# Two gated cross-attention layers with routed expert MLPs on 32 tiles

A Trainium2 kernel in raw Bass, and a series of changes to it. Each change is traced through the code, then its result is given.

Four passes run one after another over 32 tiles of `x_all`, taken as eight groups of four: single-head gated cross-attention, eight ReLU experts with top-two routing, 16-head gated cross-attention, and a SiLU expert pass with sigmoid routing. On each engine `pipeline` calls `step` with up to three groups in flight, the first two and last two steps outside the `Fori` loop. PE does the products and transposes, ACT and DVE evacuate PSUM, Pool clears buffers and helps with layer norms, and SP moves data. Scratch tensors of a pass come from `sb`, and `above` keeps `kb0` off the words of the expert buffers, because `pool_clear` clears `kb[0]` ahead of the third pass. Semaphore counts, most of them computed by `Group.at` and `Group.pair`, order all of it.

## The inputs

The reference program's inputs, by name, type and shape:

~~~text
x: float32 [32, 128, 128]
ctx_1024: float32 [32, 77, 128]
mask_SxS2_bk1: bool [128, 77]
g_xattn: float32 [2]
g_ffn: float32 [2]
L0_xattn_w_q: float32 [128, 128]
L0_xattn_w_k: float32 [128, 128]
L0_xattn_w_v: float32 [128, 128]
L0_ffn_Wg: float32 [128, 8]
L0_ffn_W1: float32 [8, 128, 256]
L0_ffn_b1: float32 [8, 256]
L0_ffn_W2: float32 [8, 256, 128]
L0_ffn_b2: float32 [8, 128]
L1_xattn_wq: float32 [128, 128]
L1_xattn_bq: float32 [128]
L1_xattn_wk: float32 [128, 128]
L1_xattn_bk: float32 [128]
L1_xattn_wv: float32 [128, 128]
L1_xattn_bv: float32 [128]
L1_xattn_wo: float32 [128, 128]
L1_xattn_bo: float32 [128]
L1_ffn_W_gate_router: float32 [128, 8]
L1_ffn_expert_bias: float32 [8]
L1_ffn_Wg: float32 [8, 128, 96]
L1_ffn_Wu: float32 [8, 128, 96]
L1_ffn_Wd: float32 [8, 96, 128]
L1_ffn_Wg_s: float32 [128, 96]
L1_ffn_Wu_s: float32 [128, 96]
L1_ffn_Wd_s: float32 [96, 128]
~~~

## The kernel

This version passes the check below. Parts that the changes do not touch are left out, as marked.

~~~python
from contextlib import ExitStack
import concourse.bass as bass
from concourse import mybir
F32 = mybir.dt.float32
F32R = mybir.dt.float32r
BF16 = mybir.dt.bfloat16
F16 = mybir.dt.float16
U8 = mybir.dt.uint8
ALU = mybir.AluOpType
ACT = mybir.ActivationFunctionType
AX = mybir.AxisListType
P = 128
D = 128
NB = 32
TG = 4
NG = NB // TG
GT = TG * P
S2 = 77
SK = 78
GK = TG * SK
E = 8
HC = 2
F1 = 96
FC = 7
NH = 16
DH = 8
HQ = 4
NC4 = NH // HQ
LAG = 3
VW = 10
EPS = 1e-5
EPS_ROUTE = 1e-20
MASK_FILL = -998244352.0
TAKEN = -3.0e38
KS = 3 * HQ * DH
# ... lines 36 to 38 left out
    def at(self, n, k):
        return n * self.c + k if self.i is None else self.i * (2 * n) + (n * self.c + k)
    def pair(self, n, k):
        return n * (self.c // 2) + k if self.i is None else self.i * n + (n * (self.c // 2) + k)
    def tiles(self):
        return bass.ds(self.at(TG, 0), TG)
# ... lines 45 to 48 left out
def pipeline(eng, step, after_first=None):
    step(Group(None, 0), None, None)
    if after_first:
        after_first()
    step(Group(None, 1), Group(None, 0), None)
    with eng.Fori(0, (NG - 2) // 2) as i:
        step(Group(i, 2), Group(i, 1), Group(i, 0))
        step(Group(i, 3), Group(i, 2), Group(i, 1))
    step(None, Group(None, NG - 1), Group(None, NG - 2))
    step(None, None, Group(None, NG - 1))
# ... lines 59 to 71 left out
WIDTH = dict(wg0=P, b2=P, sel0=E * P, w1=E * HC * P, w2=E * HC * P, wq=P, wg1=P, sel1=FC * P,
             wgu=2 * FC * P, wd=FC * P)
WCOL, NW = {}, 0
# ... lines 75 to 77 left out
WPIECE = NW // NG
assert WPIECE * NG == NW and WCOL["wg0"][1] <= WPIECE
def flamingo_kernel(nc, x, ctxT, mask, gates, ident_in, rank_in, weights, wq0, wk0, wv0T,
# ... lines 81 to 83 left out
    def sb(name, shape, dt=F32):
        return scope[0].enter_context(nc.sbuf_tensor(name, shape, dt))
# ... lines 86 to 89 left out
    def sem(name):
        return ctx.enter_context(nc.semaphore(name))
    with ctx:
        psum = ctx.enter_context(nc.psum_tensor("psum", [P, 8, 512], F32))
# ... lines 94 to 146 left out
        ROUTE_BUFS = ("val", "pick", "tmp", "first", "second", "sig", "wt")
# ... lines 148 to 185 left out
        class LayerNorm:
# ... lines 187 to 197 left out
            def dve_stats(self, v, g):
# ... lines 199 to 201 left out
                for t in range(TG):
                    ins = v.bn_stats(st[:, p, t, :], x_all[:, g.tile(t), :])
# ... lines 204 to 214 left out
            def dve_norm(self, v, g):
# ... lines 216 to 218 left out
                for t in range(TG):
                    ins = v.tensor_scalar(xo[:, p, t, :], x_all[:, g.tile(t), :], m[:, p, t, 0:1],
# ... lines 221 to 237 left out
            def act_high(self, a, g):
                a.wait_ge(self.t_ready, g.at(1, 1))
                if self.split:
                    o = xh[:, g.cols(1), :]
                    a.activation(o, self.bank.rearrange("p (a c) -> p a c", a=1), ACT.Copy).then_inc(self.hi_done, 1)
                else:
                    a.activation(self.dst[:, g.parity, :], self.bank, ACT.Copy).then_inc(self.hi_done, 1)
            def dve_low(self, v, g):
                v.wait_ge(self.hi_done, g.at(1, 1))
                v.tensor_tensor(xl[:, g.cols(1), :], self.bank.rearrange("p (a c) -> p a c", a=1),
                                xh[:, g.cols(1), :].bitcast(F32), ALU.subtract).then_inc(self.lo_done, 1)
        class RouterLogits:
# ... lines 250 to 255 left out
            def pe_product(self, pe, g):
# ... lines 257 to 260 left out
                pe.matmul(o, self.wh, l, start=False, stop=False)
                pe.matmul(o, self.wl, h, start=False, stop=True).then_inc(self.lt_ready, 1)
            def act_copy(self, a, g):
                a.wait_ge(self.lt_ready, g.at(1, 1))
                a.activation(lt_s[:, g.parity, :], self.lt_bank, ACT.Copy).then_inc(self.lt_copied, 1)
            def pe_transpose(self, pe, g):
                pe.wait_ge(self.lt_copied, g.at(1, 1))
# ... lines 268 to 271 left out
            def dve_copy(self, v, g):
                v.wait_ge(self.lg_ready, g.at(1, 1))
                v.tensor_copy(logits[:, g.tiles(), :],
                              self.lg_bank.rearrange("p (t e) -> p t e", t=TG)[:, :, 0:E]).then_inc(self.lg_copied, 1)
        def product3(pe, o, wh, wl, h, l, start=True, stop=True):
            pe.matmul(o, wh, h, start=start, stop=False)
            pe.matmul(o, wh, l, start=False, stop=False)
# ... lines 279 to 295 left out
        def act_setup(a):
            a.wait_ge(s_first, 16 * len(first))
            a.activation(tg[:], gate_in[:], ACT.Tanh).then_inc(s_tanh, 1)
            a.wait_ge(s_m0, 1)
            a.activation(w_m0[:], bank[0][:, 0:P], ACT.Copy).then_inc(s_m0e, 1)
            a.wait_ge(s_dvec, 1)
        act_parts.append(act_setup)
        def pe_setup(pe):
            pe.wait_ge(s_first, 16 * len(first))
            pe.matmul(bank[0][:, 0:P], w_wk0[:], w_wq0[:], start=True, stop=True).then_inc(s_m0, 1)
            pe.wait_ge(s_m0e, 1)
        pe_parts.append(pe_setup)
# ... lines 308 to 322 left out
        def act_setup_late(a):
            a.wait_ge(s_m0, 2)
            a.activation(bo_all[:], M1[0:1, 0:P], ACT.Copy).then_inc(s_m0e, 1)
        def pe_setup_late(pe):
            pe.wait_ge(s_dve_setup, 1)
            pe.matmul(M1[0:1, 0:P], bv1[:], wo1[:], start=True, stop=False)
            pe.matmul(M1[0:1, 0:P], ones_row[:, 0:1], bo1[:], start=False, stop=True).then_inc(s_m0, 1)
            pe.wait_ge(s_m0e, 2)
        def act_split(a_, a):
            a_.wait_ge(s_dma[a.parity], a.pair(16, 16))
            a_.activation(w_hi[:, a.cols(WPIECE)], stage[:, a.parity, :], ACT.Copy).then_inc(s_split_hi, 1)
        def pool_split(q, a):
            q.wait_ge(s_split_hi, a.at(1, 1))
# ... lines 336 to 347 left out
        A = with_a
# ... lines 349 to 360 left out
        def sp_a(sp):
            for g in range(NG):
# ... lines 363 to 372 left out
                if g >= 2:
                    sp.wait_ge(s_split, g - 1)
                sp.dma_start(stage[:, g % 2, :], weights[:, g * WPIECE:(g + 1) * WPIECE]).then_inc(s_dma[g % 2], 16)
        sp_parts.append(sp_a)
        def pool_a(q):
            def step(a, m, t):
                if t:
                    ln1.pool_rstd(q, t)
                if a:
                    ln0.pool_rstd(q, a)
                    pool_split(q, a)
            pipeline(q, step)
        pool_parts.append(pool_a)
        def pe_a(pe):
            def step(a, m, t):
# ... lines 388 to 397 left out
                if a:
# ... lines 399 to 401 left out
                    if not first:
                        pe.wait_ge(a_k_done, a.at(1, 0))
                        pe.wait_ge(a_v_done, a.at(1, 0))
                        pe.wait_ge(ln0.hi_done, a.at(1, 0))
                    pe.matmul(bank[1][:, 0:GK], w_m0[:], ctxg[:, p, :], start=True, stop=True).then_inc(a_k_ready, 1)
                    for b in range(TG):
                        ins = pe.matmul(bank[2][0:S2, b * P:(b + 1) * P], ctxg[:, p, b * SK:b * SK + S2],
# ... lines 409 to 439 left out
        def act_a(a_):
            def step(a, m, t):
                if a:
                    p = a.parity
                    a_.wait_ge(a_k_ready, a.at(1, 1))
                    a_.activation(A["k0"][:, p, :], bank[1][:, 0:GK], ACT.Copy).then_inc(a_k_done, 1)
                    a_.wait_ge(a_v_ready, a.at(1, 1))
                    a_.activation(A["v0"][:, p, :], bank[2][0:S2, :], ACT.Copy).then_inc(a_v_done, 1)
                if m:
                    p = m.parity
                    a_.wait_ge(a_sub, m.at(1, 1))
                    a_.activation(A["pr"][:, p, :, :], A["sm"][:, p, :, :], ACT.Exp,
                                  bias=zero_col[:, 0:1], scale=float(D) ** -0.5).then_inc(a_exp, 1)
                    a_.wait_ge(a_pt_ready, m.at(1, 1))
                    a_.activation(A["pt"][:, p, :], bank[4][0:S2, :], ACT.Copy).then_inc(a_pt_done, 1)
                if a:
                    act_split(a_, a)
                if t:
                    ln1.act_high(a_, t)
                if a:
                    ln0.act_high(a_, a)
                if t:
                    lg0.act_copy(a_, t)
                    if not m:
                        Route(0, HEAD, rt_tail).act_ratio(a_)
            pipeline(a_, step)
        act_parts.append(act_a)
        def dve_a(v):
            route = Route(0, HEAD, route_buffers(stage[:].rearrange("p a c -> p (a c)")))
            def step(a, m, t):
                if t:
                    p = t.parity
                    v.wait_ge(a_o_ready, t.at(1, 1))
                    for b in range(TG):
                        ins = v.scalar_tensor_tensor(
                            out=x_all[:, t.tile(b), :], in0=bank[5][:, b * P:(b + 1) * P].rearrange("p (a c) -> p a c", a=1),
                            scalar=A["rg"][:, p, b:b + 1], in1=x_all[:, t.tile(b), :], op0=ALU.mult, op1=ALU.add)
# ... lines 477 to 479 left out
                    if not m:
                        v.wait_ge(s_split, NG)
                        v.wait_ge(s_small, 16 * len(small))
                        v.wait_ge(lg0.lg_copied, NG - 1)
                        route.first(v)
                if m:
# ... lines 486 to 490 left out
                    v.tensor_tensor(A["sm"][:, p, :, :], s,
                                    A["mx"][:, p, :].unsqueeze(2).broadcast_to([P, TG, S2]), ALU.subtract).then_inc(a_sub, 1)
                if a:
                    wait_apart(v, s_x[a.parity], a.pair(16, 16))
# ... lines 495 to 503 left out
                if m:
# ... lines 505 to 509 left out
                    if m.i is None and m.c == 0:
                        v.wait_ge(s_tanh, 1)
                    v.tensor_scalar(A["rg"][:, p, :], A["ri"][:, p, :], tg[:, 0:1], None, ALU.mult).then_inc(a_rg, 1)
                    v.wait_ge(a_rg, m.at(1, 1))
                if t:
# ... lines 515 to 520 left out
        HEAD, TAIL = slice(0, NB - TG), slice(NB - TG, NB)
# ... lines 522 to 525 left out
        class Route:
# ... lines 527 to 531 left out
            def link(self, v, ins):
                Route.links += 1
                ins.then_inc(s_rchain, 1)
                v.wait_ge(s_rchain, Route.links)
            def bc(self, t):
                return t.unsqueeze(2).broadcast_to([P, self.n, E])
            def pick(self, v, values, best, onehot):
# ... lines 539 to 548 left out
            def act_ratio(self, a):
                Route.asks += 1
                a.wait_ge(s_ract, Route.asks)
                a.activation(self.r1["e"], self.r1["d"], ACT.Exp, bias=zero_col[:, 0:1]).then_inc(s_re, 1)
            def first(self, v):
                rt, r1, link = self.rt, self.r1, self.link
                if self.layer == 0:
# ... lines 556 to 564 left out
                self.pick(v, self.values, r1["m"], rt["first"][:])
            def second(self, v):
                rt, r1 = self.rt, self.r1
                self.link(v, v.scalar_tensor_tensor(out=rt["wt"][:], in0=rt["first"][:], scalar=TAKEN,
                                                    in1=self.values, op0=ALU.mult, op1=ALU.add))
                self.pick(v, rt["wt"][:], r1["m2"], rt["second"][:])
                if self.layer == 0:
                    v.tensor_tensor(r1["d"], r1["m2"], r1["m"], ALU.subtract).then_inc(s_ract, 1)
            def weights(self, v):
                rt, r1, link, bc = self.rt, self.r1, self.link, self.bc
                if self.layer == 0:
# ... lines 576 to 594 left out
                v.tensor_tensor(sc_l[:, self.tiles, :], rt["pick"][:], sc_h[:, self.tiles, :].bitcast(F32),
                                ALU.subtract).then_inc(s_route, 1)
                v.wait_ge(s_route, Route.rounds)
            def all(self, v):
                self.first(v)
                self.second(v)
                self.weights(v)
        new_scope()
        B = dict(hr=sb("b_hr", [P, 2, HC, GT]), hs=sb("b_hs", [P, 2, HC, GT]),
                 hh=sb("b_hh", [P, 2, HC, GT], F32R), hl=sb("b_hl", [P, 2, HC, GT], F32R),
                 y=sb("b_y", [P, 2, GT]))
        class ExpertPass:
            def __init__(self, name, n, y):
# ... lines 608 to 621 left out
                self.res = sem(f"{name}_residual_done")
            def first(self, g):
                return g.i is None and g.c == 0
            def before(self, eng, s, g, k, back):
                if g.i is None and self.n * g.c + k - back < 0:
                    return
                eng.wait_ge(s, g.at(self.n, k - back + 1))
            def prev(self, m, t, k, back=1):
                return (m, k - back) if k >= back else (t, self.n + k - back)
            def dve_place(self, v, a):
                p = a.parity
                if not (a.i is None and a.c < 2):
                    v.wait_ge(self.st_ready, a.at(1, -1))
                v.tensor_copy(ss[:, p, :, 0:E], sc_h[:, a.tiles(), :].bitcast(F32))
                v.tensor_copy(ss[:, p, :, 32:32 + E], sc_l[:, a.tiles(), :].bitcast(F32)).then_inc(self.ss_ready, 1)
# ... lines 637 to 641 left out
            def act_place(self, a_, a, misc):
                a_.wait_ge(self.st_ready, a.at(1, 1))
                a_.activation(st[:, a.parity, :], misc, ACT.Copy).then_inc(self.st_done, 1)
            def act_high(self, a_, g, k):
                self.before(a_, self.scaled, g, k, 0)
                self.before(a_, self.used, g, k, 2)
                q = (self.n * g.c + k) % 2
                a_.activation(*self.high(q), ACT.Copy).then_inc(self.hi_done, 1)
            def dve_low(self, v, g, k):
                self.before(v, self.hi_done, g, k, 0)
# ... lines 652 to 654 left out
            def act_y(self, a_, t, ybank):
                a_.wait_ge(self.used, t.at(self.n, self.n))
                a_.activation(self.y[:, t.parity, :], ybank, ACT.Copy).then_inc(self.y_done, 1)
            def pe_y(self, pe, t, misc):
                pe.wait_ge(self.y_done, t.at(1, 1))
# ... lines 660 to 662 left out
            def dve_residual(self, v, t, misc):
                v.wait_ge(self.yt_ready, t.at(1, 1))
                xt = x_all[:, t.tiles(), :]
                v.tensor_tensor(xt, misc.rearrange("p (b c) -> p b c", b=TG), xt, ALU.add).then_inc(self.res, 1)
                wait_apart(v, self.res, t.at(1, 1))
        Z, SBC, Y, MISC = [bank[0:2], bank[2:4]], [bank[4], bank[5]], bank[6], bank[7]
# ... lines 669 to 676 left out
        def pe_b(pe):
            pe.wait_ge(s_split, NG)
            pe.wait_ge(ln1.lo_done, NG)
            def up(g, e):
                q = e % 2
# ... lines 682 to 689 left out
                xb.before(pe, xb.scaled, g, e, 2)
                pe.matmul(SBC[q], sel0[:, e, :], st[:, g.parity, :], start=True, stop=True).then_inc(xb.bc_ready, 1)
            def down(g, e):
                q = e % 2
# ... lines 694 to 711 left out
            def step(a, m, t):
                for e in range(E if m else LAG):
                    if m:
                        up(m, e)
                    if m and e == 4 and t:
                        y_back(a, t)
                    g, k = xb.prev(m, t, e, LAG)
                    if g:
                        down(g, k)
                    if t and not m and e < 2:
                        c_prepare["pe"](pe, e)
                    if m and e == 2 and a:
                        place(a)
                    if m and e == 7 and t:
                        ln2.pe_transpose(pe, t)
                if not m:
                    if a:
                        place(a)
                    if t:
                        y_back(a, t)
                        c_prepare["pe"](pe, 2)
                        ln2.pe_transpose(pe, t)
# ... lines 734 to 744 left out
            def step(a, m, t):
                if m:
                    for e in range(E):
                        if e == LAG and t:
                            xb.act_y(a_, t, Y)
                        relu(m, e)
                        g, k = xb.prev(m, t, e)
                        if g:
                            xb.act_high(a_, g, k)
                        if e == 3 and a:
                            xb.act_place(a_, a, MISC)
                        if e == 7 and t:
                            ln2.act_high(a_, t)
                else:
                    if a:
                        xb.act_place(a_, a, MISC)
                    if t:
                        xb.act_high(a_, t, E - 1)
                        c_prepare["act"](a_, 0)
                        xb.act_y(a_, t, Y)
                        c_prepare["act"](a_, 1, 2)
                        ln2.act_high(a_, t)
            pipeline(a_, step, lambda: tail.act_ratio(a_))
        act_parts.append(act_b)
        def dve_b(v):
            tail = Route(0, TAIL, rt_tail)
            def route_last():
                v.wait_ge(lg0.lg_copied, NG)
                tail.all(v)
            v.wait_ge(s_pool, 2)
            def scale(g, e):
# ... lines 776 to 779 left out
                v.tensor_tensor(Bb["hs"][:, q, :, :], Bb["hr"][:, q, :, :],
                                SBC[q].unsqueeze(1).broadcast_to([P, HC, GT]), ALU.mult).then_inc(xb.scaled, 1)
            def low(g, k):
                xb.before(v, xb.used, g, k, 2)
                xb.dve_low(v, g, k)
            def step(a, m, t):
                if m:
                    for e in range(E):
                        scale(m, e)
                        g, k = xb.prev(m, t, e)
                        if g:
                            low(g, k)
                        if e == 0 and a:
                            xb.dve_place(v, a)
                        if e == 4 and t:
                            xb.dve_residual(v, t, MISC)
                            ln2.dve_stats(v, t)
                        if e == 5 and t:
                            ln2.dve_norm(v, t)
                        if e == 7 and t:
                            ln2.dve_low(v, t)
                else:
                    if a:
                        xb.dve_place(v, a)
                    if t:
                        low(t, E - 1)
                        c_prepare["dve"](v, 0)
                        xb.dve_residual(v, t, MISC)
                        ln2.dve_stats(v, t)
                        c_prepare["dve"](v, 1)
                        ln2.dve_norm(v, t)
                        ln2.dve_low(v, t)
                        dve_setup_late(v)
# ... lines 813 to 815 left out
            def step(a, m, t):
                if t:
                    ln2.pool_rstd(q, t)
# ... lines 819 to 821 left out
        NU = 2
        NQ = TG * NC4
        NHALF = NQ // 2
        VC = DH + 1
        w1_0 = WCOL["w1"][0]
        s0, s1_ = WCOL["sel0"][0], WCOL["sel1"][0]
        qhl = w_hi[:, s0:s0 + 2 * GT].rearrange("p (a t) -> p a t", a=2)
        khl = w_lo[:, s1_:s1_ + 2 * GK].rearrange("p (a t) -> p a t", a=2)
        qs = w_hi[:, w1_0:w1_0 + 2 * NC4 * GT].rearrange("p (a c t) -> p a c t", a=2, c=NC4)
        q_dram = nc.dram_tensor("c_q_spread", [2, P, 2, GT], F32).ap()
        k_dram = nc.dram_tensor("c_k_spread", [2, P, 2, GK], F32).ap()
        sm1 = sb("c_sm", [P, 2, 2 * HQ, S2])
        pf1 = sb("c_pf", [P, 2, 2 * HQ, S2])
        pt = sb("c_pt", [S2, NC4, HQ * P])
        o_t = sb("c_o_t", [P, NC4 * P])
        on = sb("c_on", [P, TG, D])
        ot = sb("c_ot", [P, GT])
        oi = sb("c_oi", [P, NH])
        mx1 = sb("c_mx", [P, 2, 2 * HQ])
        v4 = sb("c_v4", [S2, 2, TG, NH, VC])
        above = sb("c_above_b_buffers", [P, 2048])
        kb0 = sb("c_kb0", [P, NC4, HQ, TG, SK], F32R)
        kb1 = w_lo[:, s0:s0 + TG * NC4 * GK].rearrange("p (c j b k) -> p c j b k", c=NC4, j=HQ, b=TG)
        kb = (kb0[:], kb1)
        c_ctx = [sem("c_ctx_loaded0"), sem("c_ctx_loaded1")]
        u_ready, u_act, u_read = sem("c_prep_ready"), sem("c_prep_high"), sem("c_prep_read")
        v_ready, v_copied = sem("c_values_ready"), sem("c_values_copied")
        k_spread = [sem("c_keys_spread0"), sem("c_keys_spread1")]
        q_spread = [sem("c_queries_spread0"), sem("c_queries_spread1")]
        qk_in = [sem("c_heads_placed0"), sem("c_heads_placed1")]
        kb_zero, pv_zero = sem("c_keys_cleared"), sem("c_pv_cleared")
        s1_ready, s1_max, s1_sub, s1_exp = sem("c_scores"), sem("c_max"), sem("c_shifted"), sem("c_exp")
        t1_ready, pt_done, pv_used = sem("c_probs_t"), sem("c_probs_copied"), sem("c_pv")
        o_read, ob_ready, o_inv, o_done = sem("c_out_read"), sem("c_out_back"), sem("c_out_inverse"), sem("c_out_normed")
        ot_ready, ot_done = sem("c_out_transposed"), sem("c_out_t_copied")
        wo_ready, c_res = sem("c_projected"), sem("c_residual_done")
        M1, PV, OB = bank[6], bank[4], bank[7]
        def prep_bank(a, u):
            return bank[(0, 1, 0)[u]] if a.i is None and a.c == 0 else bank[5]
        ln3 = LayerNorm("c_ln", M1, (stats, mv, vpe, rstd, xn))
        lg1 = RouterLogits("c_router", ln3, wg1h, wg1l, M1, M1)
        def before(eng, s, n, g, k, back=0, wait=None):
            if g.i is None and n * g.c + k - back < 0:
                return
            if wait:
                wait(eng, s, g.at(n, k - back + 1))
            else:
                eng.wait_ge(s, g.at(n, k - back + 1))
        def lagged(m, t, k):
            return (m, k) if k >= 0 else (t, NQ + k)
        def route_buffers_c():
            return route_buffers(sm1[:].rearrange("p a h k -> p (a h k)"), ctxg[:].rearrange("p a k -> p (a k)"))
        def sp_c(sp):
            def load_context(a):
                if a.i is None and a.c < 2:
                    sp.wait_ge(a_v_ready, NG)
                before(sp, v_ready, 1, a, 0, 2)
                sp.dma_start(ctxg[:, a.parity, :], ctxT[:, a.cols(GK)]).then_inc(c_ctx[a.parity], 16)
            def spread_keys(a):
                p = a.parity
                before(sp, u_read, NU, a, 0)
                sp.dma_start(k_dram[p], khl.bitcast(F32)).then_inc(k_spread[p], 16)
            def place_keys(a):
                p = a.parity
                if a.i is None and a.c < 2:
                    sp.wait_ge(kb_zero, a.c + 1)
                sp.wait_ge(k_spread[p], a.pair(16, 16))
                for s, part in enumerate((0, 1, 0)):
                    for j in range(HQ):
                        r = 32 * s + DH * j
                        src = k_dram[p, :, part, :].rearrange("(c j d) k -> j d c k", c=NC4, j=HQ)[j]
                        sp.dma_start(kb[p][r:r + DH, :, j, :, :].rearrange("d c b k -> d c (b k)").bitcast(F32), src).then_inc(qk_in[p], 16)
            def spread_queries(a):
                p = a.parity
                before(sp, u_read, NU, a, 1)
                sp.dma_start(q_dram[p], qhl.bitcast(F32)).then_inc(q_spread[p], 16)
            def place_queries(a):
                p = a.parity
                sp.wait_ge(q_spread[p], a.pair(16, 16))
                if a.i is None and a.c == 0:
                    sp.wait_ge(xb.used, NG * E)
                for s, part in enumerate((0, 0, 1)):
                    src = q_dram[p, :, part, :].rearrange("(c r) t -> r c t", c=NC4)
                    sp.dma_start(qs[32 * s:32 * s + 32, p, :, :].bitcast(F32), src).then_inc(qk_in[p], 16)
            def step(a, m, t):
                if a:
                    load_context(a)
                    spread_keys(a)
                    place_keys(a)
                    spread_queries(a)
                    place_queries(a)
            pipeline(sp, step)
        sp_parts.append(sp_c)
        def pe_c(pe, early_only=False):
            def prepare(a, u):
                o = prep_bank(a, u)
                if u == 0:
                    before(pe, v_copied, 1, a, 0, 1)
                    pe.wait_ge(c_ctx[a.parity], a.pair(16, 16))
                    ins = pe.matmul(o[:, 0:GK], wk1[:], ctxg[:, a.parity, :], start=True, stop=True)
                else:
# ... lines 923 to 933 left out
            def scores(m, h):
                b = h // 2
                before(pe, s1_sub, NHALF, m, h, 1)
                if h == 0:
                    pe.wait_ge(qk_in[m.parity], m.pair(240, 240))
                    if m.i is None and m.c == 0:
                        pe.wait_ge(v_copied, 1)
                for k in range(2):
                    c = (h % 2) * 2 + k
                    o = bank[k][:, 0:GK]
                    pe.matmul(o, ident_bf[:], mask_bf[:].unsqueeze(1).broadcast_to([P, HQ, SK]), start=True, stop=False)
                    ins = pe.matmul(o, qs[0:KS, m.parity, c, b * P:(b + 1) * P],
                                    kb[m.parity][0:KS, c, :, b, :], start=False, stop=True)
                ins.then_inc(s1_ready, 1)
            def transpose(g, q):
                h = q // 2
                before(pe, s1_exp, NHALF, g, h)
                before(pe, pt_done, NQ, g, q, 2)
                for j in range(HQ):
                    ins = pe.transpose(bank[2 + q % 2][0:S2, j * P:(j + 1) * P],
                                       pf1[:, h % 2, (q % 2) * HQ + j, :], ident[:])
                ins.then_inc(t1_ready, 1)
            def values(g, k):
                b = k // 2
                before(pe, pt_done, NQ, g, 2 * k + 1)
                if k % 2 == 0:
                    before(pe, o_read, TG, g, b, 1)
                    if b == 0:
                        pe.wait_ge(v_copied, g.at(1, 1))
                        if g.i is None and g.c == 0:
                            pe.wait_ge(pv_zero, 2)
                for c in (2 * (k % 2), 2 * (k % 2) + 1):
                    for j in range(HQ):
                        ins = pe.matmul(PV[32 * j:32 * j + VC, c * P:(c + 1) * P], v4[:, g.parity, b, c * HQ + j, :],
                                        pt[:, c, j * P:(j + 1) * P], start=True, stop=True)
                ins.then_inc(pv_used, 1)
            def out_back(g, b):
                before(pe, o_read, TG, g, b)
                before(pe, o_done, TG, g, b, 1)
                for c in range(NC4):
                    ins = pe.transpose(OB[:, c * P:(c + 1) * P], o_t[:, c * P:(c + 1) * P], ident[:])
                ins.then_inc(ob_ready, 1)
            def turn_out(t):
                pe.wait_ge(o_done, t.at(TG, TG))
                for b in range(TG):
                    ins = pe.transpose(M1[:, b * P:(b + 1) * P], on[:, b, :], ident[:])
                ins.then_inc(ot_ready, 1)
            def project(t):
                pe.wait_ge(ot_done, t.at(1, 1))
                pe.matmul(M1.rearrange("p (b d) -> p b d", b=TG), ones_row[:],
                          bo_all[:].unsqueeze(1).broadcast_to([1, TG, D]), start=True, stop=False)
                for b in range(TG):
# ... lines 986 to 988 left out
            def early(*units):
                for u in units:
                    if u == 0:
                        pe.wait_ge(xb.z_read, NG * E)
                    if u < NU:
                        prepare(Group(None, 0), u)
# ... lines 995 to 998 left out
            def step(a, m, t):
                for i in range(NQ):
                    g, q = lagged(m, t, i - 10)
                    if g and q % NC4 == 0:
                        out_back(g, q // NC4)
                    g, q = lagged(m, t, i - 5)
                    if g and q % 2 == 1:
                        values(g, q // 2)
                    if t and i == 8:
                        turn_out(t)
                    g, q = lagged(m, t, i - 3)
                    if g:
                        transpose(g, q)
                    if m and i % 2 == 1 and i < NQ - 1:
                        scores(m, (i + 1) // 2)
                    if a and i == NQ - 1:
                        scores(a, 0)
                    if a and m and i in (0, 3):
                        prepare(a, i // 3)
                    if a and m and i == 6:
                        prepare_values(a)
                    if t and i == 9:
                        project(t)
                    if t and i == 13:
                        ln3.pe_transpose(pe, t)
                    if t and i == 14:
                        lg1.pe_product(pe, t)
                    if t and i == 15:
                        lg1.pe_transpose(pe, t)
            pe.wait_ge(ln2.lo_done, NG)
            pe_setup_late(pe)
            pipeline(pe, step)
        pe_parts.append(pe_c)
        def act_c(a_, early_only=False):
            def prepare(a, u):
                w = (GK, GT)[u]
                before(a_, u_ready, NU, a, u)
                a_.activation((khl, qhl)[u][:, 0, :], prep_bank(a, u)[:, 0:w], ACT.Identity,
                              bias=(bk1, bq1)[u][:, 0:1]).then_inc(u_act, 1)
            def prepare_values(a):
                before(a_, v_ready, 1, a, 0)
                before(a_, pv_used, NHALF, a, NHALF - 1, 2 * NHALF)
                a_.activation(v4[:, a.parity, :, :, 0:DH],
                              prep_bank(a, 2)[0:S2, :].rearrange("p (b h d) -> p b h d", b=TG, h=NH),
                              ACT.Copy).then_inc(v_copied, 1)
            def copy(g, q):
                before(a_, t1_ready, NQ, g, q)
                before(a_, pv_used, NHALF, g, q // 2, 2)
                a_.activation(pt[:, q % NC4, :], bank[2 + q % 2][0:S2, :], ACT.Copy).then_inc(pt_done, 1)
            def exp(m, h):
                before(a_, s1_sub, NHALF, m, h)
                before(a_, t1_ready, NQ, m, 2 * h + 1, 4)
                a_.activation(pf1[:, h % 2, :, :], sm1[:, h % 2, :, :], ACT.Exp, bias=zero_col[:, 0:1],
                              scale=exp_scale[:, 0:1]).then_inc(s1_exp, 1)
            def early(*units):
                for u in units:
                    if u < NU:
# ... lines 1056 to 1060 left out
            def step(a, m, t):
                if t and not m:
                    a_.wait_ge(lg1.lg_copied, NG - 1)
                    Route(1, HEAD, route_buffers_c()).act_sigmoid(a_)
                for i in range(NQ):
                    if m and i % 2 == 1:
                        exp(m, i // 2)
                    if t and i == 8:
                        a_.wait_ge(ot_ready, t.at(1, 1))
                        a_.activation(ot[:], M1, ACT.Copy).then_inc(ot_done, 1)
                    g, q = lagged(m, t, i - 3)
                    if g:
                        copy(g, q)
                    if a and m and i in (1, 4):
                        prepare(a, i // 3)
                    if a and m and i == 7:
                        prepare_values(a)
                    if t and i == 13:
                        ln3.act_high(a_, t)
                    if t and i == 15:
                        lg1.act_copy(a_, t)
# ... lines 1082 to 1084 left out
        def dve_c(v, early_only=False):
# ... lines 1086 to 1096 left out
                before(v, s1_ready, NHALF, m, h)
                s, mm = scores_of(h)
                v.tensor_reduce(mm, s, AX.X, ALU.max).then_inc(s1_max, 1)
            def shift(m, h):
                before(v, s1_exp, NHALF, m, h, 2)
                before(v, s1_max, NHALF, m, h)
                s, mm = scores_of(h)
                v.tensor_tensor(sm1[:, h % 2, :, :].rearrange("p (k j) s -> p k j s", k=2), s,
                                mm.unsqueeze(3).broadcast_to([P, 2, HQ, S2]), ALU.subtract).then_inc(s1_sub, 1)
            def out_copy(g, b):
                before(v, pv_used, NHALF, g, 2 * b + 1)
                before(v, ob_ready, TG, g, b, 1)
                v.tensor_copy(o_t[:], PV).then_inc(o_read, 1)
            def back():
                return OB.rearrange("p (h w) -> p h w", h=NH)
            def invert(g, b):
                before(v, ob_ready, TG, g, b)
                v.reciprocal(oi[:], back()[:, :, DH]).then_inc(o_inv, 1)
            def divide(g, b):
                before(v, o_inv, TG, g, b)
                v.tensor_tensor(on[:, b, :].rearrange("p (h d) -> p h d", h=NH), back()[:, :, 0:DH],
                                oi[:].unsqueeze(2).broadcast_to([P, NH, DH]), ALU.mult).then_inc(o_done, 1)
            def residual(t):
                v.wait_ge(wo_ready, t.at(1, 1))
                xt = x_all[:, t.tiles(), :].rearrange("p b d -> p (b d)")
                v.scalar_tensor_tensor(out=xt, in0=M1, scalar=tg[:, 1:2], in1=xt,
                                       op0=ALU.mult, op1=ALU.add).then_inc(c_res, 1)
                wait_apart(v, c_res, t.at(1, 1))
            def early(*units):
                for u in units:
                    prepare(Group(None, 0), u)
            if early_only:
                return early
            def step(a, m, t):
                for i in range(NQ):
                    if m and i % 2 == 0:
                        maximum(m, i // 2)
                    go, qo = lagged(m, t, i - 11)
                    if go and qo % NC4 == 0:
                        invert(go, qo // NC4)
                    g, q = lagged(m, t, i - 9)
                    if g and q % NC4 == 0:
                        out_copy(g, q // NC4)
                    if m and i % 2 == 0:
                        shift(m, i // 2)
                    if go and qo % NC4 == 0:
                        divide(go, qo // NC4)
                    if a and m and i in (2, 5):
                        prepare(a, i // 3)
                    if t and i == 10:
                        residual(t)
                        ln3.dve_stats(v, t)
                        if not m:
                            route.first(v)
                            route.second(v)
                    if t and i == 14:
                        ln3.dve_low(v, t)
                        if not m:
                            route.weights(v)
                    if t and i == 15:
                        lg1.dve_copy(v, t)
            v.memset(PV, 0.0).then_inc(pv_zero, 1)
            pipeline(v, step)
        dve_parts.append(dve_c)
        def pool_c(q_):
            q_.wait_ge(xb.used, NG * E)
            q_.memset(v4[:, :, :, :, DH:VC], 1.0).then_inc(pv_zero, 1)
            q_.memset(kb[1].bitcast(F32), 0.0).then_inc(kb_zero, 1)
            def step(a, m, t):
                if t:
                    ln3.pool_rstd(q_, t)
                    ln3.pool_norm(q_, t)
            pipeline(q_, step)
        pool_parts.append(pool_c)
        def pool_clear(q_):
            q_.wait_ge(s_route, 2)
            q_.wait_ge(lg0.lg_copied, NG)
            q_.memset(kb[0].bitcast(F32), 0.0).then_inc(kb_zero, 1)
        c_prepare["pool"] = pool_clear
        c_prepare["pe"] = lambda pe, *units: pe_c(pe, early_only=True)(*units)
        c_prepare["act"] = lambda a, *units: act_c(a, early_only=True)(*units)
        c_prepare["dve"] = lambda v, *units: dve_c(v, early_only=True)(*units)
        new_scope()
        B = dict(hr=sb("d_hr", [P, 2, HC, GT]), hs=sb("d_hs", [P, 2, 1, GT]),
                 hh=sb("d_hh", [P, 2, 1, GT], F32R), hl=sb("d_hl", [P, 2, 1, GT], F32R),
                 y=sb("d_y", [P, 2, GT]))
        xd = ExpertPass("d", FC, B["y"])
        sg = B["hr"]
        d_silu, d_mul = sem("d_silu_done"), sem("d_product_done")
        xd.high = lambda q: (B["hh"][:, q, 0, :], B["hs"][:, q, 0, :])
        xd.low = lambda q: (B["hl"][:, q, 0, :], B["hs"][:, q, 0, :], B["hh"][:, q, 0, :].bitcast(F32))
        def gus(w, k, c):
            return w[:, (k * FC + c) * P:(k * FC + c + 1) * P]
        def pe_d(pe):
            pe.wait_ge(ln3.lo_done, NG)
            def up(g, e):
                q = (FC * g.c + e) % 2
# ... lines 1194 to 1201 left out
                xd.before(pe, xd.scaled, g, e, 2)
                pe.matmul(SBC[q], sel1[:, e, :], st[:, g.parity, :], start=True, stop=True).then_inc(xd.bc_ready, 1)
            def down(g, e):
                q = (FC * g.c + e) % 2
# ... lines 1206 to 1218 left out
            def step(a, m, t):
                for e in range(FC if m else LAG):
                    if m:
                        up(m, e)
                    g, k = xd.prev(m, t, e, LAG)
                    if g:
                        down(g, k)
                    if m and e == 2 and a:
                        place(a)
                    if m and e == 5 and t:
                        y_back(a, t)
                if not m:
                    if a:
                        place(a)
                    if t:
                        y_back(a, t)
            pipeline(pe, step)
        pe_parts.append(pe_d)
        def act_d(a_):
            tail = Route(1, TAIL, rt_tail)
            def route_last():
                a_.wait_ge(lg1.lg_copied, NG)
                tail.act_sigmoid(a_)
            def silu(g, e):
# ... lines 1243 to 1246 left out
            def step(a, m, t):
                if m:
                    for e in range(FC):
                        if e == LAG and t:
                            xd.act_y(a_, t, Y)
                        silu(m, e)
                        g, k = xd.prev(m, t, e)
                        if g:
                            xd.act_high(a_, g, k)
                        if e == 3 and a:
                            xd.act_place(a_, a, MISC)
                else:
                    if t:
                        xd.act_high(a_, t, FC - 1)
                        xd.act_y(a_, t, Y)
                    if a:
                        xd.act_place(a_, a, MISC)
            pipeline(a_, step, route_last)
        act_parts.append(act_d)
        def dve_d(v):
# ... lines 1267 to 1275 left out
            def mul(g, e):
                q = (FC * g.c + e) % 2
                xd.before(v, d_silu, g, e, 0)
                v.tensor_tensor(sg[:, q, 1, :], sg[:, q, 0, :], Z[q][1], ALU.mult).then_inc(d_mul, 1)
            def scale(g, e):
                q = (FC * g.c + e) % 2
                xd.before(v, d_mul, g, e, 0)
                xd.before(v, xd.bc_ready, g, e, 0)
                xd.before(v, xd.lo_done, g, e, 2)
                v.tensor_tensor(B["hs"][:, q, 0, :], sg[:, q, 1, :], SBC[q], ALU.mult).then_inc(xd.scaled, 1)
            def low(g, k):
                xd.before(v, xd.used, g, k, 2)
                xd.dve_low(v, g, k)
            def step(a, m, t):
                if m:
                    for e in range(FC):
                        mul(m, e)
                        g, k = xd.prev(m, t, e)
                        if g:
                            low(g, k)
                        scale(m, e)
                        if e == 0 and a:
                            xd.dve_place(v, a)
                        if e == 6 and t:
                            xd.dve_residual(v, t, MISC)
                else:
                    if a:
                        xd.dve_place(v, a)
                    if t:
                        low(t, FC - 1)
                        xd.dve_residual(v, t, MISC)
            pipeline(v, step, lambda: tail.all(v))
        dve_parts.append(dve_d)
        def sp_d(sp):
            ov = out.rearrange("b p d -> p b d")
            with sp.Fori(0, NG // 2) as i:
                for c in range(2):
                    g = Group(i, c)
                    sp.wait_ge(xd.res, g.at(1, 1))
                    sp.dma_start(ov[:, g.tiles(), :], x_all[:, g.tiles(), :]).then_inc(s_out[c], 16)
            for c in range(2):
                sp.wait_ge(s_out[c], 16 * (NG // 2))
        sp_parts.append(sp_d)
        scope[0].close()
# ... lines 1320 to 1339 left out
_OUT_SHAPE = (NB, P, D)
def kernel(**inputs):
# ... lines 1342 to 1395 left out
    for name, v in arrays.items():
        v = np.ascontiguousarray(v)
        maps[f"in_{name}"] = v
        args[name] = nc.dram_tensor(f"in_{name}", v.shape, mybir.dt.from_np(v.dtype), kind="ExternalInput").ap()
    args["out"] = nc.dram_tensor("out_dram", _OUT_SHAPE, F32, kind="ExternalOutput").ap()
# ... lines 1401 to 1404 left out
~~~

## The check

Each version is built for the chip and then run in the instruction-level simulator with its race detector on. The run must end, and the outputs must be finite and agree with the reference within bounds. A version can fail by a data race (a PSUM bank conflict among them), a semaphore race, a deadlock, NaN or inf, wrong values, a read of memory that it has not written, or a refusal by the build. The simulator fills memory that was never written with NaN and refuses most reads of bytes that still belong to an earlier tile.

## Change 1, to the kernel above

This one passes the check and is taken as given; a later change starts from it.

~~~diff
--- before.py
+++ after.py
@@ -856,6 +856,9 @@
         ot_ready, ot_done = sem("c_out_transposed"), sem("c_out_t_copied")
         wo_ready, c_res = sem("c_projected"), sem("c_residual_done")
         M1, PV, OB = bank[6], bank[4], bank[7]
+        def own_columns(p, r):
+            o = v4[:, p].rearrange("s b (c r j) w -> s (b c) r j w", c=2, r=2, j=HQ)
+            return o[:, :, r, :, r * VC:(r + 1) * VC]
         def prep_bank(a, u):
             return bank[(0, 1, 0)[u]] if a.i is None and a.c == 0 else bank[5]
         ln3 = LayerNorm("c_ln", M1, (stats, mv, vpe, rstd, xn))
~~~

## Change 2, to the kernel above

~~~diff
--- before.py
+++ after.py
@@ -839,7 +839,6 @@
         oi = sb("c_oi", [P, NH])
         mx1 = sb("c_mx", [P, 2, 2 * HQ])
         v4 = sb("c_v4", [S2, 2, TG, NH, VC])
-        above = sb("c_above_b_buffers", [P, 2048])
         kb0 = sb("c_kb0", [P, NC4, HQ, TG, SK], F32R)
         kb1 = w_lo[:, s0:s0 + TG * NC4 * GK].rearrange("p (c j b k) -> p c j b k", c=NC4, j=HQ, b=TG)
         kb = (kb0[:], kb1)
@@ -881,10 +880,12 @@
                 p = a.parity
                 before(sp, u_read, NU, a, 0)
                 sp.dma_start(k_dram[p], khl.bitcast(F32)).then_inc(k_spread[p], 16)
-            def place_keys(a):
+            def place_keys(a, t):
                 p = a.parity
                 if a.i is None and a.c < 2:
                     sp.wait_ge(kb_zero, a.c + 1)
+                if t:
+                    sp.wait_ge(s1_ready, t.at(NHALF, NHALF))
                 sp.wait_ge(k_spread[p], a.pair(16, 16))
                 for s, part in enumerate((0, 1, 0)):
                     for j in range(HQ):
@@ -907,7 +908,7 @@
                 if a:
                     load_context(a)
                     spread_keys(a)
-                    place_keys(a)
+                    place_keys(a, t)
                     spread_queries(a)
                     place_queries(a)
             pipeline(sp, step)
@@ -1160,7 +1161,6 @@
         dve_parts.append(dve_c)
         def pool_c(q_):
             q_.wait_ge(xb.used, NG * E)
-            q_.memset(v4[:, :, :, :, DH:VC], 1.0).then_inc(pv_zero, 1)
             q_.memset(kb[1].bitcast(F32), 0.0).then_inc(kb_zero, 1)
             def step(a, m, t):
                 if t:
@@ -1172,6 +1172,7 @@
             q_.wait_ge(s_route, 2)
             q_.wait_ge(lg0.lg_copied, NG)
             q_.memset(kb[0].bitcast(F32), 0.0).then_inc(kb_zero, 1)
+            q_.memset(v4[:, :, :, :, DH:VC], 1.0).then_inc(pv_zero, 1)
         c_prepare["pool"] = pool_clear
         c_prepare["pe"] = lambda pe, *units: pe_c(pe, early_only=True)(*units)
         c_prepare["act"] = lambda a, *units: act_c(a, early_only=True)(*units)
~~~

The change drops the buffer above, adds a wait on s1_ready to place_keys, and moves the memset of ones into v4 from pool_c to pool_clear. Two things are to be checked: whether s1_ready at t.at(NHALF, NHALF) covers the last read of kb[p] without a circular wait, and whether the bytes of kb0 and v4 are free of live expert-pass buffers when pool_clear writes them.

`scores` runs for h = 0 to 7 and raises `s1_ready` once per h, so `t.at(NHALF, NHALF)` is 8(n + 1) for group n. PE matmuls complete in program order (the Trainium skill, TensorE page), so that count covers every read of `kb[p]` by `t`. The last, `scores(t, 7)`, is issued one step earlier and, of the placed keys, needs only `t`'s own 240 on `qk_in`, and `s1_sub` of `t`'s earlier scores; no circle arises.

In words per partition, `hr`, `hs`, `hh` and `hl` take 2048 each, so `hl` is 6144 to 8191. The C tensors, laid over these, take 6080 words up to `mx1`; `v4` is 6080 to 7231 and `kb0` now starts at 7232.

The ones used to follow `q_.wait_ge(xb.used, NG * E)`, 64 expert products. `pool_clear` waits for `s_route` and `lg0.lg_copied`, routing counts only. DVE's `low` for e = 0 waits on `hi_done`, an ACT count, while the memset raises `pv_zero`, awaited in `values`. The writes of `hl[0]` and `v4` are unordered: a data race. `kb0` also covers part of `hl[1]` and `y`, but e = 1 comes later.

Verdict: it fails with a data race.

Result: the version failed with a data race.

~~~text
RaceCondition: Single-core race (core 0)
WRITE(b_hl) without proper synchronization with prior op WRITE(c_v4) which is Pool instruction #61, but this WRITE is only synchronized with Pool instructions through #59.
Prior Instruction I-378 :  PL Memset out=[dt.float32@c_v4_set+8:[[1152, 77], [9, 128]]] mode=Const constant=1065353216  update:S[c_pv_cleared]++1
Current Instruction I-2123 : DVE TensorTensor wait:S[b_hidden_high]>=1 out=[dt.float32r@b_hl_set:[[2048, 128], [1, 1024]]] in=[dt.float32@b_hs_set:[[2048, 128], [1, 1024]], dt.float32@b_hh_set:[[2048, 128], [1, 1024]]] op=AluOpType.subtract  update:S[b_hidden_low]++1
~~~

## Change 3, to the kernel above

~~~diff
--- before.py
+++ after.py
@@ -839,7 +839,6 @@
         oi = sb("c_oi", [P, NH])
         mx1 = sb("c_mx", [P, 2, 2 * HQ])
         v4 = sb("c_v4", [S2, 2, TG, NH, VC])
-        above = sb("c_above_b_buffers", [P, 2048])
         kb0 = sb("c_kb0", [P, NC4, HQ, TG, SK], F32R)
         kb1 = w_lo[:, s0:s0 + TG * NC4 * GK].rearrange("p (c j b k) -> p c j b k", c=NC4, j=HQ, b=TG)
         kb = (kb0[:], kb1)
@@ -881,10 +880,12 @@
                 p = a.parity
                 before(sp, u_read, NU, a, 0)
                 sp.dma_start(k_dram[p], khl.bitcast(F32)).then_inc(k_spread[p], 16)
-            def place_keys(a):
+            def place_keys(a, t):
                 p = a.parity
                 if a.i is None and a.c < 2:
                     sp.wait_ge(kb_zero, a.c + 1)
+                if t:
+                    sp.wait_ge(s1_ready, t.at(NHALF, NHALF))
                 sp.wait_ge(k_spread[p], a.pair(16, 16))
                 for s, part in enumerate((0, 1, 0)):
                     for j in range(HQ):
@@ -907,7 +908,7 @@
                 if a:
                     load_context(a)
                     spread_keys(a)
-                    place_keys(a)
+                    place_keys(a, t)
                     spread_queries(a)
                     place_queries(a)
             pipeline(sp, step)
~~~

The change drops the buffer above, which stands before kb0, and makes place_keys wait on s1_ready for the group two earlier. Two things are to be checked: whether the bytes kb0 now occupies are no longer used by hl and y of the expert pass when pool_clear clears kb[0], and whether the s1_ready wait in place_keys is always reached by scores that need no later keys.

In words per partition, the expert tensors `hr`, `hs`, `hh` and `hl` take 2048 each and `y` 1024, so `hl[1]` is 7168 to 8191 and `y` ends at 9215. The C tensors laid over them sum to 7232 up to `v4`; `above` raised that to 9280. Without it `kb0` covers 7232 to 12223, which takes in most of `hl[1]` and all of `y`.

`pool_clear` waits for `s_route` at 2 and `lg0.lg_copied` at 8, counts of the routing that precedes the experts, and signals `kb_zero`, which SP awaits in `place_keys`. DVE's `low` for e = 1 waits for `hi_done` at 2, raised by ACT. Neither count orders the clear against the write of `hl[1]`: a data race. `hl[0]` ends at 7167, so e = 0 escapes. Expert values left in `kb0` would spoil blocks that `scores` needs at zero.

The new wait, 8 per group on `s1_ready`, is met by `scores(t, 7)`, issued one step earlier on `t`'s own 240 in `qk_in`; it closes no circle.

Verdict: it fails with a data race.

Result: the version failed with a data race.

~~~text
RaceCondition: Single-core race (core 0)
WRITE(b_hl) without proper synchronization with prior op WRITE(c_kb0) which is Pool instruction #60, but this WRITE is only synchronized with Pool instructions through #59.
Prior Instruction I-377 :  PL Memset wait:S[a_router_logits_copied]>=8 out=[dt.float32@c_kb0_set:[[4992, 128], [1, 4992]]] mode=Const constant=0  update:S[c_keys_cleared]++1
Current Instruction I-2129 : DVE TensorTensor wait:S[b_hidden_high]>=2 out=[dt.float32r@b_hl_set+1024:[[2048, 128], [1, 1024]]] in=[dt.float32@b_hs_set+1024:[[2048, 128], [1, 1024]], dt.float32@b_hh_set+1024:[[2048, 128], [1, 1024]]] op=AluOpType.subtract  update:S[b_hidden_low]++1
~~~

## Change 4, on top of change 1

~~~diff
--- before.py
+++ after.py
@@ -833,13 +833,13 @@
         sm1 = sb("c_sm", [P, 2, 2 * HQ, S2])
         pf1 = sb("c_pf", [P, 2, 2 * HQ, S2])
         pt = sb("c_pt", [S2, NC4, HQ * P])
-        o_t = sb("c_o_t", [P, NC4 * P])
+        o_t = sb("c_o_t", [P, 2 * P])
         on = sb("c_on", [P, TG, D])
         ot = sb("c_ot", [P, GT])
-        oi = sb("c_oi", [P, NH])
+        oi = sb("c_oi", [P, 2, 2, HQ])
         mx1 = sb("c_mx", [P, 2, 2 * HQ])
-        v4 = sb("c_v4", [S2, 2, TG, NH, VC])
-        above = sb("c_above_b_buffers", [P, 2048])
+        v4 = sb("c_v4", [S2, 2, TG, NH, 2 * VC])
+        above = sb("c_above_b_buffers", [P, 1152])
         kb0 = sb("c_kb0", [P, NC4, HQ, TG, SK], F32R)
         kb1 = w_lo[:, s0:s0 + TG * NC4 * GK].rearrange("p (c j b k) -> p c j b k", c=NC4, j=HQ, b=TG)
         kb = (kb0[:], kb1)
@@ -849,7 +849,7 @@
         k_spread = [sem("c_keys_spread0"), sem("c_keys_spread1")]
         q_spread = [sem("c_queries_spread0"), sem("c_queries_spread1")]
         qk_in = [sem("c_heads_placed0"), sem("c_heads_placed1")]
-        kb_zero, pv_zero = sem("c_keys_cleared"), sem("c_pv_cleared")
+        kb_zero, pv_zero, v_zero = sem("c_keys_cleared"), sem("c_pv_cleared"), sem("c_values_cleared")
         s1_ready, s1_max, s1_sub, s1_exp = sem("c_scores"), sem("c_max"), sem("c_shifted"), sem("c_exp")
         t1_ready, pt_done, pv_used = sem("c_probs_t"), sem("c_probs_copied"), sem("c_pv")
         o_read, ob_ready, o_inv, o_done = sem("c_out_read"), sem("c_out_back"), sem("c_out_inverse"), sem("c_out_normed")
@@ -964,16 +964,17 @@
                     if b == 0:
                         pe.wait_ge(v_copied, g.at(1, 1))
                         if g.i is None and g.c == 0:
-                            pe.wait_ge(pv_zero, 2)
+                            pe.wait_ge(pv_zero, 5)
                 for c in (2 * (k % 2), 2 * (k % 2) + 1):
                     for j in range(HQ):
-                        ins = pe.matmul(PV[32 * j:32 * j + VC, c * P:(c + 1) * P], v4[:, g.parity, b, c * HQ + j, :],
-                                        pt[:, c, j * P:(j + 1) * P], start=True, stop=True)
+                        ins = pe.matmul(PV[32 * j:32 * j + 2 * VC, (k % 2) * P:(k % 2 + 1) * P],
+                                        v4[:, g.parity, b, c * HQ + j, :], pt[:, c, j * P:(j + 1) * P],
+                                        start=(c % 2 == 0), stop=(c % 2 == 1))
                 ins.then_inc(pv_used, 1)
             def out_back(g, b):
                 before(pe, o_read, TG, g, b)
                 before(pe, o_done, TG, g, b, 1)
-                for c in range(NC4):
+                for c in range(2):
                     ins = pe.transpose(OB[:, c * P:(c + 1) * P], o_t[:, c * P:(c + 1) * P], ident[:])
                 ins.then_inc(ob_ready, 1)
             def turn_out(t):
@@ -1041,9 +1042,12 @@
             def prepare_values(a):
                 before(a_, v_ready, 1, a, 0)
                 before(a_, pv_used, NHALF, a, NHALF - 1, 2 * NHALF)
-                a_.activation(v4[:, a.parity, :, :, 0:DH],
-                              prep_bank(a, 2)[0:S2, :].rearrange("p (b h d) -> p b h d", b=TG, h=NH),
-                              ACT.Copy).then_inc(v_copied, 1)
+                if a.i is None and a.c == 0:
+                    a_.wait_ge(v_zero, 1)
+                vv = prep_bank(a, 2)[0:S2, :].rearrange("p (bc r j d) -> p bc r j d", bc=2 * TG, r=2, j=HQ)
+                for r in range(2):
+                    ins = a_.activation(own_columns(a.parity, r)[:, :, :, 0:DH], vv[:, :, r], ACT.Copy)
+                ins.then_inc(v_copied, 1)
             def copy(g, q):
                 before(a_, t1_ready, NQ, g, q)
                 before(a_, pv_used, NHALF, g, q // 2, 2)
@@ -1109,16 +1113,22 @@
             def out_copy(g, b):
                 before(v, pv_used, NHALF, g, 2 * b + 1)
                 before(v, ob_ready, TG, g, b, 1)
-                v.tensor_copy(o_t[:], PV).then_inc(o_read, 1)
+                v.tensor_copy(o_t[:], PV[:, 0:2 * P]).then_inc(o_read, 1)
             def back():
-                return OB.rearrange("p (h w) -> p h w", h=NH)
+                return OB[:, 0:2 * P].rearrange("p (c j w) -> p c j w", c=2, j=HQ)[:, :, :, 0:2 * VC].rearrange(
+                    "p c j (r d) -> p c j r d", r=2)
             def invert(g, b):
                 before(v, ob_ready, TG, g, b)
-                v.reciprocal(oi[:], back()[:, :, DH]).then_inc(o_inv, 1)
+                for r in range(2):
+                    ins = v.reciprocal(oi[:, r], back()[:, :, :, r, DH])
+                ins.then_inc(o_inv, 1)
             def divide(g, b):
                 before(v, o_inv, TG, g, b)
-                v.tensor_tensor(on[:, b, :].rearrange("p (h d) -> p h d", h=NH), back()[:, :, 0:DH],
-                                oi[:].unsqueeze(2).broadcast_to([P, NH, DH]), ALU.mult).then_inc(o_done, 1)
+                o = on[:, b, :].rearrange("p (c r j d) -> p c r j d", c=2, r=2, j=HQ)
+                for r in range(2):
+                    ins = v.tensor_tensor(o[:, :, r], back()[:, :, :, r, 0:DH],
+                                          oi[:, r].unsqueeze(3).broadcast_to([P, 2, HQ, DH]), ALU.mult)
+                ins.then_inc(o_done, 1)
             def residual(t):
                 v.wait_ge(wo_ready, t.at(1, 1))
                 xt = x_all[:, t.tiles(), :].rearrange("p b d -> p (b d)")
@@ -1163,7 +1173,11 @@
         dve_parts.append(dve_c)
         def pool_c(q_):
             q_.wait_ge(xb.used, NG * E)
-            q_.memset(v4[:, :, :, :, DH:VC], 1.0).then_inc(pv_zero, 1)
+            q_.memset(v4[:], 0.0).then_inc(v_zero, 1)
+            q_.wait_ge(v_zero, 1)
+            for p in range(2):
+                for r in range(2):
+                    q_.memset(own_columns(p, r)[:, :, :, DH:VC], 1.0).then_inc(pv_zero, 1)
             q_.memset(kb[1].bitcast(F32), 0.0).then_inc(kb_zero, 1)
             def step(a, m, t):
                 if t:
~~~

The change packs two heads into each PV block by widening v4 with zeroed columns and accumulating pairs of matmuls, resizes o_t and above, and reshapes oi to match. Two things are to be checked: whether each start=True matmul in values clears only its own pair's quadrant of PV before the partner accumulates, and whether v_zero and pv_zero order pool_c's memsets before prepare_values and values without a cycle.

In `values` c takes an even value, then the next odd one, with j inside. Each matmul writes 18 rows from 32 * j, inside quadrant j. The Trainium skill's PSUM page says a starting matmul clears written bits, not data, on its bank and quadrants. Between a head of even c and its partner of odd c only other quadrants are started, so the partner finds its bits set and adds. The next k clears bits of a finished block whose data stays. Zero columns in `v4` keep the two heads' nine rows apart.

Pool zeroes `v4` after `xb.used` reaches 64, waits for `v_zero`, then issues four memsets of ones; with DVE's `v.memset(PV, 0.0)` they make the 5 that `values` awaits. ACT writes columns 0:DH, the ones fill column DH. ACT meets its `v_zero` wait after units 0 and 1 and after `xb.act_y(a_, t, Y)`. Pool's remaining work before `pool_c`, the last `ln2.pool_rstd`, needs `dve_stats`, hence `y_back`, hence that `act_y`: no cycle. Sizes give 8128 + 1152 = 9280, so `kb0` stays above the experts' 9216 words.

Verdict: it passes the check.

Result: the version passed the check.

## Change 5, on top of change 4

~~~diff
--- before.py
+++ after.py
@@ -1186,8 +1186,7 @@
             pipeline(q_, step)
         pool_parts.append(pool_c)
         def pool_clear(q_):
-            q_.wait_ge(s_route, 2)
-            q_.wait_ge(lg0.lg_copied, NG)
+            q_.wait_ge(xb.scaled, E - 2)
             q_.memset(kb[0].bitcast(F32), 0.0).then_inc(kb_zero, 1)
         c_prepare["pool"] = pool_clear
         c_prepare["pe"] = lambda pe, *units: pe_c(pe, early_only=True)(*units)
@@ -1313,6 +1312,8 @@
                         scale(m, e)
                         if e == 0 and a:
                             xd.dve_place(v, a)
+                        if xd.first(m) and e in (1, 3, 5):
+                            (tail.first, tail.second, tail.weights)[e // 2](v)
                         if e == 6 and t:
                             xd.dve_residual(v, t, MISC)
                 else:
@@ -1321,7 +1322,7 @@
                     if t:
                         low(t, FC - 1)
                         xd.dve_residual(v, t, MISC)
-            pipeline(v, step, lambda: tail.all(v))
+            pipeline(v, step)
         dve_parts.append(dve_d)
         def sp_d(sp):
             ov = out.rearrange("b p d -> p b d")
~~~

The change makes pool_clear wait on xb.scaled alone and spreads the last routing round of dve_d over the first group's expert loop. Two things are to be checked: whether xb.scaled at E - 2 implies that every earlier user of the bytes of kb[0] has finished, and whether the rt_tail buffers and the routing semaphores stay valid across the mul, low and scale calls between tail.first and tail.weights.

The sixth increment of `xb.scaled` is `scale` of group 0 at e = 5. DVE has by then passed `low` for k = 3, where `dve_low` waits for `hi_done` at 4. ACT raises that only after `lambda: tail.act_ratio(a_)`, which waits for `tail.second`. On DVE `tail.all(v)` follows `v.wait_ge(lg0.lg_copied, NG)`, and `weights` ends by waiting for `s_route`, here at 2. The new wait therefore implies both removed ones and covers the same users. `kb0` starts at word 9280, above the experts' 9216. In that step t is None, so no `ln2` work of Pool is needed to reach 6.

`xd.first(m)` holds only in `step(Group(None, 1), Group(None, 0), None)`, outside `Fori`. There e // 2 gives 0, 1, 2: the order of `all`, each once, so `Route.links` matches `s_rchain`. `mul`, `low` and `scale` write the `d_` tensors; `rt_tail` already serves `dve_b`, before that scope opens. `mul` at e = 0 waits on `d_silu`, which ACT reaches after `tail.act_sigmoid(a_)`. Tiles 28 to 31 are read by `dve_place` for group 7, steps later.

Verdict: it passes the check.

Result: the version passed the check.
